# A change to a kernel

A Trainium2 kernel in raw Bass. Each change is traced through the code before it is run; then its result is given, and at the end why.

## The inputs

From the reference program:

~~~python
kernel_name = 'mk_xattn_seq_d4_seqx_r8_c4ca42'
~~~

The reference program's inputs, by name, type and shape:

~~~text
x: float32 [16, 256, 128]
ctx_768: float32 [16, 64, 96]
L0_xattn_pre_w1: float32 [96, 128]
L0_xattn_pre_w2: float32 [128, 128]
L0_xattn_norm_w: float32 [4, 128]
L0_xattn_in_proj_w: float32 [4, 512, 128]
L0_xattn_conv_w: float32 [4, 256, 4]
L0_xattn_conv_b: float32 [4, 256]
L0_xattn_x_proj_w: float32 [4, 40, 256]
L0_xattn_dt_proj_w: float32 [4, 256, 8]
L0_xattn_dt_proj_b: float32 [4, 256]
L0_xattn_A_log: float32 [4, 256, 16]
L0_xattn_D_param: float32 [4, 256]
L0_xattn_out_proj_w: float32 [4, 128, 256]
L0_xattn_final_norm_w: float32 [128]
L1_xattn_Wq: float32 [128, 1024]
L1_xattn_Wk: float32 [96, 1024]
L1_xattn_Wv: float32 [96, 1024]
L1_xattn_Wo: float32 [1024, 128]
L1_xattn_bo: float32 [128]
L1_xattn_gamma: float32 [128]
L1_xattn_beta: float32 [128]
L2_xattn_ln1_g: float32 [128]
L2_xattn_ln1_b: float32 [128]
L2_xattn_ln2_g: float32 [128]
L2_xattn_ln2_b: float32 [128]
L2_xattn_ln3_g: float32 [128]
L2_xattn_ln3_b: float32 [128]
L2_xattn_Wq1: float32 [128, 1024]
L2_xattn_Wk1: float32 [128, 1024]
L2_xattn_Wv1: float32 [128, 1024]
L2_xattn_Wo1: float32 [1024, 128]
L2_xattn_bo1: float32 [128]
L2_xattn_Wq2: float32 [128, 1024]
L2_xattn_Wk2: float32 [96, 1024]
L2_xattn_Wv2: float32 [96, 1024]
L2_xattn_Wo2: float32 [1024, 128]
L2_xattn_bo2: float32 [128]
L2_xattn_Wff1: float32 [128, 1024]
L2_xattn_bff1: float32 [1024]
L2_xattn_Wff2: float32 [512, 128]
L2_xattn_bff2: float32 [128]
L3_xattn_wq1: float32 [128, 1024]
L3_xattn_wk1: float32 [128, 1024]
L3_xattn_wv1: float32 [128, 1024]
L3_xattn_wo1: float32 [1024, 128]
L3_xattn_g1: float32 [128]
L3_xattn_b1: float32 [128]
L3_xattn_wq2: float32 [128, 1024]
L3_xattn_wk2: float32 [96, 1024]
L3_xattn_wv2: float32 [96, 1024]
L3_xattn_wo2: float32 [1024, 128]
L3_xattn_g2: float32 [128]
L3_xattn_b2: float32 [128]
L3_xattn_w_ff: float32 [128, 1024]
L3_xattn_b_ff: float32 [1024]
L3_xattn_w_out: float32 [512, 128]
L3_xattn_b_out: float32 [128]
L3_xattn_g3: float32 [128]
L3_xattn_b3: float32 [128]
~~~

## The kernel

This version passes the check below. Parts that the changes do not touch are left out, as marked.

~~~python
import concourse.bass as bass
from concourse import mybir
import numpy as np
from contextlib import ExitStack
F32 = mybir.dt.float32
BF16 = mybir.dt.bfloat16
ALU = mybir.AluOpType
ACT = mybir.ActivationFunctionType
AX = mybir.AxisListType
P = 128
NB = 16
SEQ = 256
CTX = 64
CD = 96
TOK = CTX + SEQ
# ... lines 16 to 18 left out
TAPS = 4
DTR = 8
GS = 4
# ... lines 22 to 26 left out
HEADS = 16
DH = 64
INNER = HEADS * DH
NCH = INNER // P
FF = 512
NT = SEQ // P
# ... lines 33 to 36 left out
def bcast(ap, at, n):
    dims = [list(x) for x in ap.ap]
    dims.insert(at, [0, n])
    return bass.AP(ap.tensor, ap.offset, dims)
def mamba(nc, sb, ps, sem, dram, hT, ident, ones_mean, eps):
# ... lines 42 to 54 left out
    lnv = sb("lnv", [P, TOK], F32)
    rstd = sb("rstd", [P, TOK], F32)
    hn = sb("hn", [P, TAPS - 1 + TOK], F32)
# ... lines 58 to 60 left out
    mx = sb("mx", [P, HALF, TOK], F32)
# ... lines 62 to 79 left out
    PY = [ps(4 + h) for h in range(HALF)]
# ... lines 81 to 105 left out
    with nc.Block() as block:
# ... lines 107 to 256 left out
            def a(out, in_, func, **kw):
                return nc.scalar.activation(out, in_, func, **kw)
# ... lines 259 to 385 left out
            def normed(n, b):
                dve.wait_ge(s["rstd"], n + 1 + 1)
                dve.wait_ge(s["z_mm"], n * 2 + 1)
                v.scalar_tensor_tensor(hn[:, TAPS - 1:], hT[:, bass.ds(b, 1), :].rearrange("p a b -> p (a b)"),
                                       vec[:, V_NORM:V_NORM + 1], rstd[:], ALU.mult, ALU.mult).then_inc(s["hn"], 1)
# ... lines 391 to 406 left out
            def residual(n, b):
                dve.wait_ge(s["out_mm"], n + 1 + 1)
                h = hT[:, bass.ds(b, 1), :].rearrange("p a b -> p (a b)")
                v.tensor_tensor(h, h, F1[:, :TOK], ALU.add).then_inc(s["res"], 1)
# ... lines 411 to 452 left out
        def _(gp):
# ... lines 454 to 505 left out
class Norm:
# ... lines 507 to 509 left out
        self.lnv = sb(f"lnv_{tag}", [P, cols], F32)
# ... lines 511 to 513 left out
        self.s = {k: sem(f"{tag}_{k}") for k in ("mean_mm", "xc", "sqx", "var_mm", "lnv", "rstd", "hn0", "hn")}
    def mean_mm(self, pe, n, out, x):
        pe.matmul(out, self.ones_mean[:], x, start=True, stop=True).then_inc(self.s["mean_mm"], 1)
    def centre(self, nc, dve, n, mean, x, cut):
        dve.wait_ge(self.s["mean_mm"], n + 1)
        dve.wait_ge(self.s["sqx"], n)
        nc.vector.tensor_tensor(cut(self.xc[:]), x, cut(mean), ALU.subtract).then_inc(self.s["xc"], 1)
# ... lines 521 to 523 left out
    def var_mm(self, pe, n, out):
        pe.wait_ge(self.s["sqx"], n + 1)
        pe.matmul(out, self.ones_mean[:], self.sqx[:], start=True, stop=True).then_inc(self.s["var_mm"], 1)
    def rsqrt(self, nc, act, n, var):
        act.wait_ge(self.s["var_mm"], n + 1)
        nc.scalar.activation(self.lnv[:], var, ACT.Ln, bias=self.eps[:, 0:1]).then_inc(self.s["lnv"], 1)
        act.wait_ge(self.s["lnv"], n + 1)
        act.wait_ge(self.s["hn0"], n)
        nc.scalar.activation(self.rstd[:], self.lnv[:], ACT.Exp, scale=-0.5).then_inc(self.s["rstd"], 1)
    def scale_shift(self, nc, dve, n, gamma, beta, out):
        dve.wait_ge(self.s["rstd"], n + 1)
        nc.vector.scalar_tensor_tensor(self.hn0[:], self.xc[:], gamma, self.rstd[:],
                                       ALU.mult, ALU.mult).then_inc(self.s["hn0"], 1)
        dve.wait_ge(self.s["hn0"], n + 1)
        nc.vector.tensor_scalar(out, self.hn0[:], beta, None, ALU.add).then_inc(self.s["hn"], 1)
# ... lines 539 to 545 left out
def x_of(hT, b):
    if isinstance(b, int):
        return hT[:, b, CTX:]
    return hT[:, bass.ds(b, 1), CTX:].rearrange("p a b -> p (a b)")
class Cross:
    def __init__(self, nc, ps, sem, hT, ident, ones_mean, eps, ctxT):
        self.nc, self.ps, self.hT, self.ident, self.ctxT = nc, ps, hT, ident, ctxT
# ... lines 553 to 559 left out
    def run(self, index, w, vecs, pre, post, has_bias, next_loads):
        nc, ps, s, hT, ctxT, ident = self.nc, self.ps, self.sem, self.hT, self.ctxT, self.ident
        n0 = index * NB
        with ExitStack() as ctx:
            def sb(name, shape, dt):
                return ctx.enter_context(nc.sbuf_tensor(f"{name}_x{index}", shape, dt))
# ... lines 566 to 569 left out
            ln = Norm(sb, norm_sem, "cn", SEQ, self.ones_mean, self.eps)
            hn = [sb(f"hn{q}", [P, SEQ], F32) for q in range(2)]
            G = sb("G", [CD, NCH, 2, P], F32)
            H = sb("H", [CD, 2, NCH, P], F32)
            cx = [sb(f"cx{q}", [CD, CTX], F32) for q in range(2)]
            M = [sb(f"M{q}", [P, HEADS * CTX], F32) for q in range(2)]
            VO = [sb(f"VO{q}", [P, NCH, P], F32) for q in range(2)]
            pb = [sb(f"pb{t}", [P, HEADS * CTX], F32) for t in range(NT)]
            mxr = [sb(f"mxr{t}", [P, HEADS], F32) for t in range(NT)]
            sm = [sb(f"sm{t}", [P, HEADS], F32) for t in range(NT)]
            rc = [sb(f"rc{t}", [P, HEADS], F32) for t in range(NT)]
            pT = sb("pT", [P, NCH, SEQ], F32)
            NM = ps(0)
            W = [ps(1), ps(2)]
            S = [ps(3), ps(4)]
            T = [ps(5), ps(6)]
            O = ps(7)
            def heads(ap):
                return ap.rearrange("p (h k) -> p h k", k=CTX)
            with nc.Block() as block:
                @block.sync
                def _(sp):
                    next_loads(sp)
                @block.tensor
                def _(pe):
# ... lines 595 to 603 left out
                    def gh(mm_sem, banks, lhsT, rhs, i):
                        for e in range(2):
                            for j in range(4):
                                c = 4 * i + j
                                mm = pe.matmul(banks[e][:CD, j * P:(j + 1) * P], lhsT[DH * e:DH * e + DH, c, :],
                                               rhs[DH * e:DH * e + DH, c, :], start=True, stop=True)
                            mm.then_inc(mm_sem, 1)
                    def m_mm(n, q):
                        pe.wait_ge(s["cx"], n + 1)
                        pe.wait_ge(s["vo_ev"], n * 2)
                        for h in range(HEADS):
                            mm = pe.matmul(W[h // 8][:, (h % 8) * CTX:(h % 8 + 1) * CTX], G[:, h // 2, h % 2, :],
# ... lines 616 to 618 left out
                    def vo_mm(n, q):
                        for f in range(2):
                            pe.wait_ge(s["m_ev"], n * 2 + (f + 1))
                            for e in range(2):
                                mm = pe.matmul(W[f][CTX * e:CTX * e + CTX, :], cx[q][:],
                                               H[:, e, f * 4:(f + 1) * 4, :].rearrange("p a b -> p (a b)"),
                                               start=True, stop=True)
                            mm.then_inc(s["vo_mm"], 1)
# ... lines 627 to 631 left out
                    def trans(n, t, first):
                        pe.wait_ge(s["pn"], n * 2 + (t + 1))
                        for f in range(2):
                            if not (first and t == 0):
                                pe.wait_ge(s["t_ev"], n * 4 + 2 * t + f - 1)
                            for c in range(4):
                                mm = pe.transpose(T[f][:, c * P:(c + 1) * P], pb[t][:, (f * 4 + c) * P:(f * 4 + c + 1) * P], ident[:])
                            mm.then_inc(s["t_mm"], 1)
                    def out(n, q):
                        pe.wait_ge(s["t_ev"], n * 4 + 4)
                        pe.wait_ge(s["vo_ev"], n * 2 + 2)
                        pe.wait_ge(s["res"], n)
                        for c in range(NCH):
                            mm = pe.matmul(O[:, :SEQ], VO[q][:, c, :], pT[:, c, :], start=(c == 0), stop=(c == NCH - 1))
                        mm.then_inc(s["o_mm"], 1)
# ... lines 647 to 676 left out
                def _(act):
                    a = nc.scalar.activation
                    def g_ev(i, banks):
                        for e in range(2):
                            act.wait_ge(s["g_mm"], index * 4 + 2 * i + e + 1)
                            a(G[:, 4 * i:4 * i + 4, e, :], banks[e][:CD, :].rearrange("p (a b) -> p a b", b=P),
                              ACT.Copy, scale=pre).then_inc(s["g_ev"], 1)
# ... lines 684 to 689 left out
                    def vo_ev(n, q, first):
                        if not first:
                            act.wait_ge(s["o_mm"], n - 1)
                        for f in range(2):
                            act.wait_ge(s["vo_mm"], n * 2 + (f + 1))
                            a(VO[q][:, f * 4:(f + 1) * 4, :].rearrange("p a b -> p (a b)"), W[f][:],
                              ACT.Copy).then_inc(s["vo_ev"], 1)
# ... lines 697 to 719 left out
                def _(dve):
                    v = nc.vector
                    def h_ev(i, banks):
                        for e in range(2):
                            dve.wait_ge(s["h_mm"], index * 4 + 2 * i + e + 1)
                            v.tensor_scalar(H[:, e, 4 * i:4 * i + 4, :].rearrange("p a b -> p (a b)"), banks[e][:CD, :],
                                            post, None, ALU.mult).then_inc(s["h_ev"], 1)
# ... lines 727 to 729 left out
                    def normed(n, q, first):
                        if not first:
                            dve.wait_ge(s["s_mm"], n * 4 - 4)
                        ln.scale_shift(nc, dve, n, vecs[:, 0:1], vecs[:, 1:2], hn[q][:])
                    def shifted(n, t, first):
                        for f in range(2):
                            dve.wait_ge(s["s_mm"], n * 4 + (2 * t + f + 1))
                            v.tensor_reduce(mxr[t][:, f * 8:(f + 1) * 8], heads(S[f][:]), AX.X, ALU.max).then_inc(s["mx"], 1)
                        if not first:
                            dve.wait_ge(s["t_mm"], n * 4 + (2 * t - 2))
                        for f in range(2):
                            dve.wait_ge(s["mx"], n * 4 + (2 * t + f + 1))
                            v.tensor_tensor(heads(pb[t][:, f * 512:(f + 1) * 512]), heads(S[f][:]),
                                            bcast(mxr[t][:, f * 8:(f + 1) * 8], 2, CTX), ALU.subtract).then_inc(s["sub"], 1)
                    def denominators(n, t):
                        dve.wait_ge(s["ex"], n * 2 + (t + 1))
                        v.tensor_reduce(sm[t][:], heads(pb[t][:]), AX.X, ALU.add).then_inc(s["sum"], 1)
                        dve.wait_ge(s["sum"], n * 2 + (t + 1))
                        v.reciprocal(rc[t][:], sm[t][:]).then_inc(s["rec"], 1)
                    def evacuate(n, t):
                        if t == 0:
                            dve.wait_ge(s["o_mm"], n)
                        for f in range(2):
                            dve.wait_ge(s["t_mm"], n * 4 + (2 * t + f + 1))
                            v.tensor_copy(pT[:, f * 4:(f + 1) * 4, t * P:(t + 1) * P],
                                          T[f][:].rearrange("p (c k) -> p c k", k=P)).then_inc(s["t_ev"], 1)
                    def residual(n, b):
                        dve.wait_ge(s["o_mm"], n + 1)
                        x = x_of(hT, b)
                        if has_bias:
                            v.scalar_tensor_tensor(x, O[:, :SEQ], vecs[:, 2:3], x, ALU.add, ALU.add).then_inc(s["res"], 1)
                        else:
                            v.tensor_tensor(x, O[:, :SEQ], x, ALU.add).then_inc(s["res"], 1)
                    def prologue(n, q):
                        ln.centre(nc, dve, n, NM[:, :SEQ], x_of(hT, 0), lambda z: z)
                        v.tensor_copy(cx[q][:], ctxT[:, 0:CTX]).then_inc(s["cx"], 1)
                        h_ev(0, T)
                        h_ev(1, W)
                        normed(n, q, True)
                    def step(n, b, q, first, last):
# ... lines 770 to 772 left out
                        if not first:
                            residual(n - 1, b - 1)
                        if not last:
                            ln.centre(nc, dve, n + 1, NM[:, :SEQ], x_of(hT, b + 1), lambda z: z)
                        denominators(n, 0)
                        shifted(n, 1, first)
                        if not last:
                            normed(n + 1, 1 - q, False)
# ... lines 781 to 783 left out
                        if last:
                            residual(n, b)
# ... lines 786 to 788 left out
                def _(gp):
                    def prologue(n, q):
                        pass
                    def step(n, b, q, first, last):
                        for t in range(NT):
                            gp.wait_ge(s["rec"], n * 2 + (t + 1))
                            gp.tensor_tensor(heads(pb[t][:]), heads(pb[t][:]), bcast(rc[t][:], 2, CTX),
                                             ALU.mult).then_inc(s["pn"], 1)
                    batches(gp, n0, prologue, step)
class SelfAttention:
    def __init__(self, nc, ps, sem, hT, ident, ones_mean, eps):
# ... lines 800 to 812 stand in the diff
            def norm_sem(name):
                if name not in self.norm_sem:
# ... lines 815 to 857 stand in the diff
                            for t in range(NT):
                                mm = pe.transpose(T[:, k * SEQ + t * P:k * SEQ + (t + 1) * P],
                                                  pb[h % 2][:, t, k * P:(k + 1) * P], ident[:])
# ... lines 861 to 1083 stand in the diff
    def __init__(self, nc, ps, sem, hT, ones_mean, eps):
        self.nc, self.ps, self.hT, self.ones_mean, self.eps = nc, ps, hT, ones_mean, eps
        self.sem = {k: sem("f_" + k) for k in ("up_mm", "gelu", "act", "out_mm", "res", "store")}
        self.norm_sem = {}
        self.make_sem = sem
    def run(self, index, w, vecs, out, next_loads):
        nc, ps, s, hT = self.nc, self.ps, self.sem, self.hT
        STEPS = NB // 2
        n0 = index * STEPS
        C2 = 2 * SEQ
        with ExitStack() as ctx:
            def sb(name, shape, dt):
                return ctx.enter_context(nc.sbuf_tensor(f"{name}_f{index}", shape, dt))
# ... lines 1097 to 1100 left out
            ln = Norm(sb, norm_sem, "fn", C2, self.ones_mean, self.eps)
            hn = sb("hn", [P, C2], F32)
            gl = [sb(f"gl{i}", [P, C2], F32) for i in range(2)]
            ff = [sb(f"ff{i}", [P, C2], F32) for i in range(2)]
            MEAN, VAR, OUT = ps(0), ps(1), ps(6)
            A, G = [ps(2), ps(3)], [ps(4), ps(5)]
            NC = FF // P
            def x_pair(m):
                return hT[:, bass.ds(m * 2, 2), CTX:]
# ... lines 1110 to 1117 left out
            with nc.Block() as block:
                @block.sync
                def _(sp):
                    next_loads(sp)
                    if out is not None:
                        def store(n, m, last):
                            sp.wait_ge(s["res"], n + 1)
# ... lines 1125 to 1128 left out
                def _(pe):
                    def mean(n, m):
                        pe.wait_ge(ln.s["xc"], n)
                        ln.mean_mm(pe, n, two(MEAN[:]), x_pair(m))
                    def var(n):
                        pe.wait_ge(ln.s["lnv"], n)
                        ln.var_mm(pe, n, VAR[:])
                    def up(n, c):
                        if c == 0:
                            pe.wait_ge(ln.s["hn"], n + 1)
                        else:
                            pe.wait_ge(s["act"], n * NC + (c - 1))
                        pe.matmul(A[c % 2][:], w["up"][:, c * P:(c + 1) * P], hn[:], start=True, stop=True)
                        pe.matmul(G[c % 2][:], w["up"][:, FF + c * P:FF + (c + 1) * P], hn[:],
# ... lines 1143 to 1168 left out
                def _(act):
# ... lines 1170 to 1189 left out
                def _(dve):
                    v = nc.vector
                    def normed(n):
                        dve.wait_ge(s["up_mm"], n * NC)
                        ln.scale_shift(nc, dve, n, vecs[:, 0:1], vecs[:, 1:2], hn[:])
# ... lines 1195 to 1213 left out
def prefix(nc, sb, ps, sem, dram, hT, ctxT, w1, w2, ones_mean, eps, ident, consts):
    s = {k: sem("p_" + k) for k in ("ctx", "x", "up_mm", "silu", "down_mm", "copy")}
    mid = sb("mid", [P, 2, 512], F32)
    with nc.Block() as block:
        @block.sync
        def _(sp):
# ... lines 1220 to 1226 left out
        def _(pe):
# ... lines 1228 to 1234 left out
        def _(act):
# ... lines 1236 to 1239 left out
        def _(dve):
# ... lines 1241 to 1248 left out
def final_norm(nc, sb, ps, sem, hT, weight, vec_sem, ones_mean, eps):
    s = {k: sem("n_" + k) for k in ("sq", "ms_mm", "lnv", "rstd", "x")}
    sq = sb("sq_n", [P, 2, SEQ], F32)
    lnv = sb("lnv_n", [P, 2, SEQ], F32)
    rstd = sb("rstd_n", [P, 2, SEQ], F32)
    MS = ps(0)
    with nc.Block() as block:
# ... lines 1256 to 1260 left out
        def _(pe):
            def step(m):
                pe.wait_ge(s["sq"], m + 1)
                pe.wait_ge(s["lnv"], m)
# ... lines 1265 to 1268 left out
        def _(act):
            def step(m):
                act.wait_ge(s["ms_mm"], m)
                nc.scalar.activation(sq[:], hT[:, bass.ds(m * 2, 2), CTX:], ACT.Square).then_inc(s["sq"], 1)
                act.wait_ge(s["ms_mm"], m + 1)
                nc.scalar.activation(lnv[:].rearrange("p a b -> p (a b)"), MS[:], ACT.Ln, bias=eps[:, 0:1]).then_inc(s["lnv"], 1)
                act.wait_ge(s["lnv"], m + 1)
                act.wait_ge(s["x"], m)
                nc.scalar.activation(rstd[:], lnv[:], ACT.Exp, scale=-0.5).then_inc(s["rstd"], 1)
# ... lines 1278 to 1280 left out
        def _(dve):
            def step(m):
                dve.wait_ge(s["rstd"], m + 1)
                x = hT[:, bass.ds(m * 2, 2), CTX:]
                nc.vector.scalar_tensor_tensor(x, x, weight, rstd[:], ALU.mult, ALU.mult).then_inc(s["x"], 1)
            dve.wait_ge(vec_sem, 16)
            steps(dve, step)
NVEC = 11
STAGES = [
    ("cross", "L1"), ("self", "L2a"), ("cross", "L2b"), ("ff", "L2c"),
    ("self", "L3a"), ("cross", "L3b"), ("ff", "L3c"),
]
def megakernel(nc, dram, out):
    ctx = ExitStack()
    with ctx:
        def sb(name, shape, dt):
            return ctx.enter_context(nc.sbuf_tensor(name, shape, dt))
        def sem(name):
            return ctx.enter_context(nc.semaphore(name))
        banks = [ctx.enter_context(nc.psum_tensor(f"bank{i}", [P, 512], F32)) for i in range(8)]
        def ps(i):
            return banks[i]
        hT = sb("hT", [P, NB, TOK], F32)
        ident = sb("ident", [P, P], F32)
# ... lines 1305 to 1307 left out
        vecs = sb("vecs", [P, 1 + len(STAGES) * NVEC], F32)
# ... lines 1309 to 1311 left out
        def stage_weights(k):
            kind, tag = STAGES[k]
            r = regions[k % 2]
            w = {"sem": wsems[k]}
            if kind == "ff":
                w["up"], w["down"] = r[:, 0, :], r[:, 1, 0:512].rearrange("p (c d) -> p c d", d=P)
                loads = [(r[:, 0, :], dram[tag + "_up"]), (r[:, 1, 0:512], dram[tag + "_down"])]
            elif kind == "cross":
                w["qT"] = r[:, 0, :].rearrange("p (c d) -> p c d", d=P)
                for i, x in ((1, "kT"), (2, "vT")):
                    w[x] = r[:, i, :NCH * CD].rearrange("p (c d) -> p c d", d=CD)
                w["o"] = r[:, 3, :].rearrange("p (c d) -> p c d", d=P)
# ... lines 1324 to 1332 stand in the diff
        def load_stage(k):
            def issue(sp):
                if k < len(STAGES):
                    for dst, src in stage_weights(k)[1]:
                        sp.dma_start(dst, src).then_inc(wsems[k], 16)
            return issue
        with ExitStack() as inner:
            def sbi(name, shape, dt):
                return inner.enter_context(nc.sbuf_tensor(name, shape, dt))
            w1 = sbi("w1", [CD, P], F32)
            w2 = sbi("w2", [P, P], F32)
            prefix(nc, sbi, ps, sem, dram, hT, ctxT, w1, w2, ones_mean, eps, ident, consts)
        with nc.Block() as block:
            @block.sync
            def _(sp):
                sp.dma_start(vecs[:], dram["vecs"]).then_inc(vec_sem, 16)
                load_stage(0)(sp)
        with ExitStack() as inner:
            def sbm(name, shape, dt):
                return inner.enter_context(nc.sbuf_tensor(name, shape, dt))
            mamba(nc, sbm, ps, sem, dram, hT, ident, ones_mean, eps)
        with ExitStack() as inner:
            def sbn(name, shape, dt):
                return inner.enter_context(nc.sbuf_tensor(name, shape, dt))
            final_norm(nc, sbn, ps, sem, hT, vecs[:, 0:1], vec_sem, ones_mean, eps)
        cross = Cross(nc, ps, sem, hT, ident, ones_mean, eps, ctxT)
        attend = SelfAttention(nc, ps, sem, hT, ident, ones_mean, eps)
        feed = FeedForward(nc, ps, sem, hT, ones_mean, eps)
        def stage_vecs(k):
            return vecs[:, 1 + k * NVEC:1 + (k + 1) * NVEC]
        w = [stage_weights(k)[0] for k in range(len(STAGES))]
        scale = DH ** -0.5
        cross.run(0, w[0], stage_vecs(0), 1.0, scale, True, load_stage(1))
        attend.run(0, w[1], stage_vecs(1), True, load_stage(2))
        cross.run(1, w[2], stage_vecs(2), scale, 1.0, True, load_stage(3))
        feed.run(0, w[3], stage_vecs(3), None, load_stage(4))
        attend.run(1, w[4], stage_vecs(4), False, load_stage(5))
        cross.run(2, w[5], stage_vecs(5), scale, 1.0, False, load_stage(6))
        feed.run(1, w[6], stage_vecs(6), out, load_stage(7))
def kernel(**inputs):
# ... lines 1373 to 1380 left out
    def chunks(a):
        return a.reshape(-1, P, a.shape[1]).transpose(1, 0, 2).reshape(P, -1)
    d = {
# ... lines 1384 to 1396 left out
                               m("A_log").reshape(LAYERS, HALF, P, NS).transpose(0, 2, 1, 3).reshape(LAYERS, P, HALF * NS)],
                              axis=2).reshape(LAYERS * P, NV),
        "ident": np.eye(P, dtype=np.float32),
    }
    sel = np.zeros((3, 2 * NS, 2 * NS, P), ml_dtypes.bfloat16)
    sel[:, np.arange(2 * NS), np.arange(2 * NS), :] = 1
    d["sel"] = sel.reshape(3 * 2 * NS, 2 * NS, P)
    columns = [m("final_norm_w")[:, None]]
    zero = np.zeros((P, 1), np.float32)
# ... lines 1406 to 1415 stand in the diff
        return g["L1_xattn_" + x]
    def n2(x):
# ... lines 1418 to 1434 stand in the diff
    d["vecs"] = np.concatenate(columns, axis=1)
    nc = _bacc.Bacc("TRN2", target_bir_lowering=False, num_devices=1)
    arrays = {"in_" + k: np.ascontiguousarray(v) for k, v in d.items()}
    dram = {k: nc.dram_tensor("in_" + k, arrays["in_" + k].shape, mybir.dt.from_np(arrays["in_" + k].dtype),
                              kind="ExternalInput").ap() for k in d}
    out = nc.dram_tensor("out_xT", (P, NB, SEQ), F32, kind="ExternalOutput").ap()
    megakernel(nc, dram, out)
    r = _run(nc, [arrays], core_ids=[0])
    return np.ascontiguousarray(r.results[0]["out_xT"].transpose(1, 2, 0))
~~~

## The check

Each version is built for the chip and then run in the instruction-level simulator with its race detector on. The run must end, and the outputs must be finite and agree with the reference within bounds. A version can fail by a data race, a semaphore race, a deadlock, NaN or inf, wrong values, a read of memory that it has not written, or a refusal by the build. The simulator fills memory that was never written with NaN and refuses most reads of bytes that still belong to an earlier tile.

## Change 1, to the kernel above

~~~diff
--- before.py
+++ after.py
@@ -800,13 +800,15 @@
         self.nc, self.ps, self.hT, self.ident = nc, ps, hT, ident
         self.ones_mean, self.eps = ones_mean, eps
         self.sem = {k: sem("s_" + k) for k in (
-            "qk_mm", "v_mm", "q_ev", "k_ev", "v_ev", "s_mm", "mx", "ex", "t_mm", "pt_ev", "pv_mm", "rec",
-            "o_ev", "ot_mm", "ot_ev", "out_mm", "res")}
+            "g_mm", "h_mm", "g_ev", "h_ev", "a_mm", "a_ev", "vo_mm", "vo_ev", "s_mm", "mx", "ex", "rec", "pn",
+            "t_mm", "pt_ev", "pv_mm", "res")}
         self.norm_sem = {}
         self.make_sem = sem
     def run(self, index, w, vecs, has_bias, next_loads):
         nc, ps, s, hT, ident = self.nc, self.ps, self.sem, self.hT, self.ident
         n0 = index * NB
+        QUADS = HEADS // 4
+        NVO = QUADS * NT
         with ExitStack() as ctx:
             def sb(name, shape, dt):
                 return ctx.enter_context(nc.sbuf_tensor(f"{name}_s{index}", shape, dt))
@@ -815,43 +817,57 @@
                     self.norm_sem[name] = self.make_sem(name)
                 return self.norm_sem[name]
             ln = Norm(sb, norm_sem, "sn", SEQ, self.ones_mean, self.eps)
-            hn = sb("hn", [P, SEQ], F32)
-            qT = [sb(f"qT{q}", [P, NCH, SEQ], F32) for q in range(2)]
-            kT = [sb(f"kT{q}", [P, NCH, SEQ], F32) for q in range(2)]
-            vv = [sb(f"vv{q}", [P, NT, INNER], F32) for q in range(2)]
+            hn = [sb(f"hn{q}", [P, SEQ], F32) for q in range(2)]
+            G = sb("G", [P, NCH, 2, P], F32)
+            H = sb("H", [P, NCH, 2, P], F32)
+            A = [sb(f"A{i}", [P, SEQ], F32) for i in range(2)]
+            VO = sb("VO", [P, NT, HEADS, P], F32)
             pb = [sb(f"pb{i}", [P, NT, SEQ], F32) for i in range(2)]
             pT = [sb(f"pT{i}", [P, NT, SEQ], F32) for i in range(2)]
             nmx = [sb(f"nmx{i}", [P, NT], F32) for i in range(4)]
-            sm = sb("sm", [P, NT, HEADS], F32)
-            rc = sb("rc", [P, NT, HEADS], F32)
-            ob = sb("ob", [P, NT, INNER], F32)
-            oT = sb("oT", [P, NCH, SEQ], F32)
+            sm = [sb(f"sm{i}", [P, NT], F32) for i in range(4)]
+            rc = [sb(f"rc{i}", [P, NT], F32) for i in range(2)]
             S = [ps(0), ps(1), ps(2)]
-            T = ps(3)
-            O = [ps(4), ps(5)]
-            G = [ps(6), ps(7)]
+            T, AB, VB = ps(3), ps(4), ps(5)
+            O = [ps(6), ps(7)]
             def s_of(h):
                 return 1 if h == HEADS - 1 else h % 3
             def back(h):
                 return next(d for d in range(1, HEADS) if s_of((h - d) % HEADS) == s_of(h))
+            VO_SLOTS = {2: 2, 3: 3, 7: 4, 8: 5, 11: 6, 12: 7, 14: 8, 15: 9}
             with nc.Block() as block:
                 @block.sync
                 def _(sp):
                     next_loads(sp)
                 @block.tensor
                 def _(pe):
+                    def gh(mm_sem, banks, lhsT, rhs, i):
+                        for e in range(2):
+                            for j in range(4):
+                                c = 4 * i + j
+                                mm = pe.matmul(banks[e][:, j * P:(j + 1) * P], lhsT[DH * e:DH * e + DH, c, :],
+                                               rhs[DH * e:DH * e + DH, c, :], start=True, stop=True)
+                            mm.then_inc(mm_sem, 1)
+                    def a_mm(n, q, h):
+                        pe.wait_ge(s["a_ev"], n * 16 + h)
+                        if h == 0:
+                            pe.wait_ge(ln.s["hn"], n + 1)
+                        pe.matmul(AB[:, :SEQ], G[:, h // 2, h % 2, :], hn[q][:], start=True, stop=True).then_inc(s["a_mm"], 1)
                     def scores(n, q, h, first):
                         if h >= back(h) or not first:
                             pe.wait_ge(s["ex"], n * 32 + 2 * (h - back(h) + 1))
-                        o, c = DH * (h % 2), h // 2
-                        pe.wait_ge(s["q_ev"], n * 8 + (c + 1))
-                        pe.wait_ge(s["k_ev"], n * 8 + (c + 1))
+                        pe.wait_ge(s["a_ev"], n * 16 + (h + 1))
                         for t in range(NT):
-                            mm = pe.matmul(S[s_of(h)][:, t * SEQ:(t + 1) * SEQ], qT[q][o:o + DH, c, t * P:(t + 1) * P],
-                                           kT[q][o:o + DH, c, :], start=True, stop=True)
+                            mm = pe.matmul(S[s_of(h)][:, t * SEQ:(t + 1) * SEQ], hn[q][:, t * P:(t + 1) * P],
+                                           A[h % 2][:], start=True, stop=True)
                         mm.then_inc(s["s_mm"], 1)
+                    def vo_mm(n, q, i):
+                        pe.wait_ge(s["vo_ev"], n * NVO + i)
+                        c = i // NT * 2
+                        pe.matmul(VB[:], hn[q][:, (i % NT) * P:(i % NT + 1) * P],
+                                  H[:, c:c + 2].rearrange("p c e k -> p (c e k)"), start=True, stop=True).then_inc(s["vo_mm"], 1)
                     def trans(n, h, free):
-                        pe.wait_ge(s["ex"], n * 32 + (2 * h + 2))
+                        pe.wait_ge(s["pn"], n * 32 + (2 * h + 2))
                         if free:
                             pe.wait_ge(s["pt_ev"], n * 16 + h)
                         for k in range(NT):
@@ -861,223 +877,184 @@
                         mm.then_inc(s["t_mm"], 1)
                     def pv(n, q, h):
                         pe.wait_ge(s["pt_ev"], n * 16 + (h + 1))
+                        if h % 4 == 0:
+                            pe.wait_ge(s["vo_ev"], n * NVO + (h // 4 + 1) * NT)
                         if h == 0:
-                            pe.wait_ge(s["v_ev"], n * 4 + 4)
-                        if h % 8 == 0:
-                            pe.wait_ge(s["o_ev"], n * 4 + 2 * (h // 8))
-                        for t in range(NT):
-                            for k in range(NT):
-                                mm = pe.matmul(O[t][:, (h % 8) * DH:(h % 8 + 1) * DH], pT[h % 2][:, k, t * P:(t + 1) * P],
-                                               vv[q][:, k, h * DH:(h + 1) * DH], start=(k == 0), stop=(k == NT - 1))
+                            pe.wait_ge(s["res"], n)
+                        for k in range(NT):
+                            mm = pe.matmul(O[q][:, :SEQ], VO[:, k, h, :], pT[h % 2][:, k, :],
+                                           start=(h == 0 and k == 0), stop=(h == HEADS - 1 and k == NT - 1))
                         mm.then_inc(s["pv_mm"], 1)
-                    def ot_mm(n, f, t, g):
-                        pe.wait_ge(s["o_ev"], n * 4 + (2 * f + t + 1))
-                        for c in range(4):
-                            mm = pe.transpose(G[g][:, c * P:(c + 1) * P], ob[:, t, (4 * f + c) * P:(4 * f + c + 1) * P], ident[:])
-                        mm.then_inc(s["ot_mm"], 1)
-                    def out(n):
-                        pe.wait_ge(s["ot_ev"], n * 4 + 4)
-                        for c in range(NCH):
-                            mm = pe.matmul(G[0][:, :SEQ], w["o"][:, c, :], oT[:, c, :], start=(c == 0), stop=(c == NCH - 1))
-                        mm.then_inc(s["out_mm"], 1)
-                    def qk(n, c):
-                        pe.wait_ge(ln.s["hn"], n + 1)
-                        if c >= 2:
-                            pe.wait_ge(s["k_ev"], n * 8 + (c - 1))
-                        for i, name in enumerate(("q", "k")):
-                            mm = pe.matmul(G[c % 2][:, i * SEQ:(i + 1) * SEQ], w[name][:, c * P:(c + 1) * P], hn[:],
-                                           start=True, stop=True)
-                        mm.then_inc(s["qk_mm"], 1)
-                    def v_mm(n, i):
-                        k, f = i // 2, i % 2
-                        if i >= 2:
-                            pe.wait_ge(s["v_ev"], n * 4 + (i - 1))
-                        pe.matmul(G[i % 2][:], hn[:, k * P:(k + 1) * P], w["v"][:, f * 512:(f + 1) * 512],
-                                  start=True, stop=True).then_inc(s["v_mm"], 1)
                     def prologue(n, q):
-                        ln.mean_mm(pe, n, G[1][:, :SEQ], x_of(hT, 0))
-                        ln.var_mm(pe, n, G[1][:, SEQ:])
-                        for c in range(NCH):
-                            qk(n, c)
-                        pe.wait_ge(s["q_ev"], n * 8 + 8)
-                        pe.wait_ge(s["k_ev"], n * 8 + 8)
-                        for i in range(4):
-                            v_mm(n, i)
+                        ln.mean_mm(pe, n, VB[:, :SEQ], x_of(hT, 0))
+                        gh(s["g_mm"], S[0:2], w["kT"], w["qT"], 0)
+                        gh(s["g_mm"], (S[2], AB), w["kT"], w["qT"], 1)
+                        gh(s["h_mm"], (T, O[0]), w["vT"], w["o"], 0)
+                        ln.var_mm(pe, n, VB[:, SEQ:])
+                        pe.wait_ge(s["g_ev"], index * 4 + 1)
+                        gh(s["h_mm"], (O[1], S[0]), w["vT"], w["o"], 1)
+                        pe.wait_ge(s["g_ev"], index * 4 + 4)
+                        a_mm(n, q, 0)
+                        pe.wait_ge(s["h_ev"], index * 4 + 4)
                         scores(n, q, 0, True)
+                        a_mm(n, q, 1)
+                        for i in range(NT):
+                            vo_mm(n, q, i)
                         scores(n, q, 1, True)
+                        a_mm(n, q, 2)
                     def step(n, b, q, first, last):
                         for h in range(HEADS):
                             if h + 2 < HEADS:
                                 scores(n, q, h + 2, first)
                             elif not last:
                                 scores(n + 1, 1 - q, h + 2 - HEADS, False)
+                            if h + 3 < HEADS:
+                                a_mm(n, q, h + 3)
+                            elif not last:
+                                a_mm(n + 1, 1 - q, h + 3 - HEADS)
                             trans(n, h, not (first and h == 0))
+                            i = VO_SLOTS.get(h, None)
+                            if i is not None:
+                                if i < NVO:
+                                    if i == 4 and not last:
+                                        pe.wait_ge(ln.s["lnv"], n + 2)
+                                    vo_mm(n, q, i)
+                                elif not last:
+                                    vo_mm(n + 1, 1 - q, i - NVO)
                             if h:
                                 pv(n, q, h - 1)
                             elif not first:
                                 pv(n - 1, 1 - q, HEADS - 1)
-                            if h == 1 and not first:
-                                pe.wait_ge(s["v_ev"], n * 4 + 4)
-                                ot_mm(n - 1, 1, 0, 0)
-                                ot_mm(n - 1, 1, 1, 1)
-                            if h == 2 and not first:
-                                out(n - 1)
-                            if h == 2 and not last:
-                                pe.wait_ge(s["v_ev"], n * 4 + 4)
-                                pe.wait_ge(s["ot_ev"], n * 4)
-                                ln.mean_mm(pe, n + 1, G[1][:, :SEQ], x_of(hT, b + 1))
-                            if h == 3 and not last:
-                                ln.var_mm(pe, n + 1, G[1][:, SEQ:])
-                            if 5 <= h < 13 and not last:
-                                if h == 5:
-                                    pe.wait_ge(s["res"], n)
-                                qk(n + 1, h - 5)
-                            if h == 13:
-                                if last:
-                                    pe.wait_ge(s["res"], n)
-                                else:
-                                    pe.wait_ge(s["q_ev"], n * 8 + 16)
-                                    pe.wait_ge(s["k_ev"], n * 8 + 16)
-                                ot_mm(n, 0, 0, 0)
-                                ot_mm(n, 0, 1, 1)
-                            if h >= 14 and not last:
-                                if h == 14:
-                                    pe.wait_ge(s["ot_ev"], n * 4 + 2)
-                                v_mm(n + 1, 2 * (h - 14))
-                                v_mm(n + 1, 2 * (h - 14) + 1)
+                            if h == 4 and not last:
+                                pe.wait_ge(s["vo_ev"], n * NVO + 4)
+                                ln.mean_mm(pe, n + 1, VB[:, :SEQ], x_of(hT, b + 1))
+                            if h == 5 and not last:
+                                ln.var_mm(pe, n + 1, VB[:, SEQ:])
                         if last:
                             pv(n, q, HEADS - 1)
-                            pe.wait_ge(s["ot_ev"], n * 4 + 2)
-                            ot_mm(n, 1, 0, 0)
-                            ot_mm(n, 1, 1, 1)
-                            out(n)
                     pe.wait_ge(w["sem"], w["count"])
                     batches(pe, n0, prologue, step)
                 @block.scalar
                 def _(act):
                     a = nc.scalar.activation
-                    def q_ev(n, q, c):
-                        act.wait_ge(s["qk_mm"], n * 8 + (c + 1))
-                        a(qT[q][:, c, :], G[c % 2][:, :SEQ], ACT.Copy, scale=DH ** -0.5).then_inc(s["q_ev"], 1)
-                    def v_ev(n, q, i):
-                        act.wait_ge(s["v_mm"], n * 4 + (i + 1))
-                        k, f = i // 2, i % 2
-                        a(vv[q][:, k, f * 512:(f + 1) * 512], G[i % 2][:], ACT.Copy).then_inc(s["v_ev"], 1)
-                    def ot_ev(n, f):
-                        if f == 0:
-                            act.wait_ge(s["out_mm"], n)
-                        for t in range(NT):
-                            act.wait_ge(s["ot_mm"], n * 4 + (2 * f + t + 1))
-                            a(oT[:, 4 * f:4 * f + 4, t * P:(t + 1) * P], G[t][:].rearrange("p (c k) -> p c k", k=P),
-                              ACT.Copy).then_inc(s["ot_ev"], 1)
+                    def g_ev(i, banks):
+                        for e in range(2):
+                            act.wait_ge(s["g_mm"], index * 4 + 2 * i + e + 1)
+                            a(G[:, 4 * i:4 * i + 4, e, :], banks[e][:].rearrange("p (a b) -> p a b", b=P),
+                              ACT.Copy, scale=DH ** -0.5).then_inc(s["g_ev"], 1)
+                    def a_ev(n, h, first):
+                        act.wait_ge(s["a_mm"], n * 16 + (h + 1))
+                        if not first:
+                            act.wait_ge(s["s_mm"], n * 16 + (h - 1))
+                        a(A[h % 2][:], AB[:, :SEQ], ACT.Copy).then_inc(s["a_ev"], 1)
+                    def vo_ev(n, i, first):
+                        act.wait_ge(s["vo_mm"], n * NVO + (i + 1))
+                        quad, k = i // NT, i % NT
+                        if not first:
+                            act.wait_ge(s["pv_mm"], n * 16 - 16 + 4 * (quad + 1))
+                        a(VO[:, k, 4 * quad:4 * quad + 4, :].rearrange("p a b -> p (a b)"), VB[:], ACT.Copy).then_inc(s["vo_ev"], 1)
                     def expo(n, h, free):
                         act.wait_ge(s["mx"], n * 16 + (h + 1))
                         if free:
                             act.wait_ge(s["t_mm"], n * 16 + (h - 1))
                         for t in range(NT):
                             a(pb[h % 2][:, t, :], S[s_of(h)][:, t * SEQ:(t + 1) * SEQ], ACT.Exp, bias=nmx[h % 4][:, t:t + 1],
-                              accum_out=sm[:, t, h:h + 1]).then_inc(s["ex"], 1)
+                              accum_out=sm[h % 4][:, t:t + 1]).then_inc(s["ex"], 1)
                     def prologue(n, q):
                         ln.square(nc, act, n)
-                        ln.rsqrt(nc, act, n, G[1][:, SEQ:])
-                        for c in range(NCH):
-                            q_ev(n, q, c)
-                        for i in range(4):
-                            v_ev(n, q, i)
+                        g_ev(0, S[0:2])
+                        g_ev(1, (S[2], AB))
+                        ln.rsqrt(nc, act, n, VB[:, SEQ:])
+                        a_ev(n, 0, True)
+                        a_ev(n, 1, True)
+                        for i in range(NT):
+                            vo_ev(n, i, True)
                         expo(n, 0, False)
+                        a_ev(n, 2, False)
                     def step(n, b, q, first, last):
                         for h in range(HEADS):
                             if h + 1 < HEADS:
                                 expo(n, h + 1, not (first and h == 0))
                             elif not last:
                                 expo(n + 1, 0, True)
-                            if h == 1 and not first:
-                                ot_ev(n - 1, 1)
-                            if h == 2 and not last:
+                            if h + 3 < HEADS:
+                                a_ev(n, h + 3, False)
+                            elif not last:
+                                a_ev(n + 1, h + 3 - HEADS, False)
+                            i = VO_SLOTS.get(h, None)
+                            if i is not None:
+                                if i < NVO:
+                                    vo_ev(n, i, first)
+                                elif not last:
+                                    vo_ev(n + 1, i - NVO, False)
+                            if h == 4 and not last:
                                 ln.square(nc, act, n + 1)
-                            if h == 3 and not last:
-                                ln.rsqrt(nc, act, n + 1, G[1][:, SEQ:])
-                            if 5 <= h < 13 and not last:
-                                q_ev(n + 1, 1 - q, h - 5)
-                            if h == 13:
-                                ot_ev(n, 0)
-                            if h >= 14 and not last:
-                                if h == 14 and not first:
-                                    act.wait_ge(s["pv_mm"], n * 16)
-                                v_ev(n + 1, 1 - q, 2 * (h - 14))
-                                v_ev(n + 1, 1 - q, 2 * (h - 14) + 1)
-                        if last:
-                            ot_ev(n, 1)
+                            if h == 6 and not last:
+                                ln.rsqrt(nc, act, n + 1, VB[:, SEQ:])
                     nc.scalar.preload_act_table_set("natural_log_exp_and_others")
                     batches(act, n0, prologue, step)
                 @block.vector
                 def _(dve):
                     v = nc.vector
-                    def k_ev(n, q, c):
-                        dve.wait_ge(s["q_ev"], n * 8 + (c + 1))
-                        v.tensor_copy(kT[q][:, c, :], G[c % 2][:, SEQ:]).then_inc(s["k_ev"], 1)
+                    def h_ev(i, banks):
+                        for e in range(2):
+                            dve.wait_ge(s["h_mm"], index * 4 + 2 * i + e + 1)
+                            v.tensor_copy(H[:, 4 * i:4 * i + 4, e, :],
+                                          banks[e][:].rearrange("p (a b) -> p a b", b=P)).then_inc(s["h_ev"], 1)
                     def maximum(n, h):
                         dve.wait_ge(s["s_mm"], n * 16 + (h + 1))
                         v.tensor_reduce(nmx[h % 4][:], S[s_of(h)][:].rearrange("p (t k) -> p t k", k=SEQ), AX.X, ALU.max,
                                         negate=True).then_inc(s["mx"], 1)
+                    def divide(n, h):
+                        dve.wait_ge(s["ex"], n * 32 + (2 * h + 2))
+                        v.reciprocal(rc[h % 2][:], sm[h % 4][:]).then_inc(s["rec"], 1)
+                        dve.wait_ge(s["rec"], n * 16 + (h + 1))
+                        for t in range(NT):
+                            v.tensor_scalar(pb[h % 2][:, t, :], pb[h % 2][:, t, :], rc[h % 2][:, t:t + 1], None,
+                                            ALU.mult).then_inc(s["pn"], 1)
                     def pt_ev(n, h, free):
                         dve.wait_ge(s["t_mm"], n * 16 + (h + 1))
                         if free:
                             dve.wait_ge(s["pv_mm"], n * 16 + (h - 1))
                         v.tensor_copy(pT[h % 2][:].rearrange("p a b -> p (a b)"), T[:]).then_inc(s["pt_ev"], 1)
-                    def o_ev(n, f, free):
-                        dve.wait_ge(s["ex"], n * 32 + 16 * (f + 1))
-                        v.reciprocal(rc[:, :, 8 * f:8 * f + 8], sm[:, :, 8 * f:8 * f + 8]).then_inc(s["rec"], 1)
-                        dve.wait_ge(s["pv_mm"], n * 16 + 8 * (f + 1))
-                        dve.wait_ge(s["rec"], n * 2 + (f + 1))
-                        for t in range(NT):
-                            if f == 1:
-                                dve.wait_ge(s["ot_mm"], n * 4 + 2)
-                            elif free:
-                                dve.wait_ge(s["ot_mm"], n * 4 + (t - 3))
-                            v.tensor_tensor(ob[:, t, 512 * f:512 * f + 512].rearrange("p (h d) -> p h d", d=DH),
-                                            O[t][:].rearrange("p (h d) -> p h d", d=DH),
-                                            bcast(rc[:, t, 8 * f:8 * f + 8], 2, DH), ALU.mult).then_inc(s["o_ev"], 1)
-                    def residual(n, b):
-                        dve.wait_ge(s["out_mm"], n + 1)
+                    def residual(n, b, q):
+                        dve.wait_ge(s["pv_mm"], n * 16 + 16)
                         x = x_of(hT, b)
                         if has_bias:
-                            v.scalar_tensor_tensor(x, G[0][:, :SEQ], vecs[:, 2:3], x, ALU.add, ALU.add).then_inc(s["res"], 1)
+                            v.scalar_tensor_tensor(x, O[q][:, :SEQ], vecs[:, 2:3], x, ALU.add, ALU.add).then_inc(s["res"], 1)
                         else:
-                            v.tensor_tensor(x, G[0][:, :SEQ], x, ALU.add).then_inc(s["res"], 1)
-                    def normed(n):
-                        dve.wait_ge(s["v_mm"], n * 4)
-                        ln.scale_shift(nc, dve, n, vecs[:, 0:1], vecs[:, 1:2], hn[:])
+                            v.tensor_tensor(x, O[q][:, :SEQ], x, ALU.add).then_inc(s["res"], 1)
+                    def normed(n, q, first):
+                        if not first:
+                            dve.wait_ge(s["vo_mm"], n * NVO - NVO)
+                        ln.scale_shift(nc, dve, n, vecs[:, 0:1], vecs[:, 1:2], hn[q][:])
                     def prologue(n, q):
-                        ln.centre(nc, dve, n, G[1][:, :SEQ], x_of(hT, 0), lambda z: z)
-                        normed(n)
-                        for c in range(NCH):
-                            k_ev(n, q, c)
+                        ln.centre(nc, dve, n, VB[:, :SEQ], x_of(hT, 0), lambda z: z)
+                        h_ev(0, (T, O[0]))
+                        h_ev(1, (O[1], S[0]))
+                        normed(n, q, True)
                         maximum(n, 0)
                         maximum(n, 1)
+                        divide(n, 0)
                     def step(n, b, q, first, last):
                         for h in range(HEADS):
                             if h + 2 < HEADS:
                                 maximum(n, h + 2)
                             elif not last:
                                 maximum(n + 1, h + 2 - HEADS)
+                            if h + 1 < HEADS:
+                                divide(n, h + 1)
+                            elif not last:
+                                divide(n + 1, 0)
                             pt_ev(n, h, not (first and h < 2))
-                            if h == 0 and not first:
-                                o_ev(n - 1, 1, True)
-                            if h == 2:
-                                if not first:
-                                    residual(n - 1, b - 1)
-                                if not last:
-                                    ln.centre(nc, dve, n + 1, G[1][:, :SEQ], x_of(hT, b + 1), lambda z: z)
+                            if h == 2 and not first:
+                                residual(n - 1, b - 1, 1 - q)
                             if h == 4 and not last:
-                                normed(n + 1)
-                            if 5 <= h < 13 and not last:
-                                k_ev(n + 1, 1 - q, h - 5)
-                            if h == 8:
-                                o_ev(n, 0, not first)
+                                ln.centre(nc, dve, n + 1, VB[:, :SEQ], x_of(hT, b + 1), lambda z: z)
+                            if h == 7 and not last:
+                                normed(n + 1, 1 - q, False)
                         if last:
-                            o_ev(n, 1, True)
-                            residual(n, b)
+                            residual(n, b, q)
                     dve.wait_ge(w["sem"], w["count"])
                     batches(dve, n0, prologue, step)
 class FeedForward:
@@ -1324,9 +1301,10 @@
                 loads = [(r[:, 0, :], dram[tag + "_qT"]), (r[:, 1, :NCH * CD], dram[tag + "_kT"]),
                          (r[:, 2, :NCH * CD], dram[tag + "_vT"]), (r[:, 3, :], dram[tag + "_o"])]
             else:
-                w["q"], w["k"], w["v"] = r[:, 0, :], r[:, 1, :], r[:, 2, :]
-                w["o"] = r[:, 3, :].rearrange("p (c d) -> p c d", d=P)
-                loads = [(r[:, i, :], dram[f"{tag}_{x}"]) for i, x in enumerate("qkvo")]
+                names = ("qT", "kT", "vT", "o")
+                for i, x in enumerate(names):
+                    w[x] = r[:, i, :].rearrange("p (c d) -> p c d", d=P)
+                loads = [(r[:, i, :], dram[f"{tag}_{x}"]) for i, x in enumerate(names)]
             w["count"] = 16 * len(loads)
             return w, loads
         wsems = [sem(f"w_{tag}") for _, tag in STAGES]
@@ -1406,10 +1384,8 @@
     def vectors(gamma, beta, bias, wide=None):
         columns.extend([gamma[:, None], beta[:, None], zero if bias is None else bias[:, None]])
         columns.append(np.zeros((P, NVEC - 3), np.float32) if wide is None else wide.reshape(NVEC - 3, P).T)
-    def cross_weights(tag, q, k, v, o):
+    def attention_weights(tag, q, k, v, o):
         d[tag + "_qT"], d[tag + "_kT"], d[tag + "_vT"], d[tag + "_o"] = chunks(q.T), chunks(k.T), chunks(v.T), chunks(o)
-    def self_weights(tag, q, k, v, o):
-        d[tag + "_q"], d[tag + "_k"], d[tag + "_v"], d[tag + "_o"] = q, k, v, chunks(o)
     def ff_weights(tag, up, down):
         d[tag + "_up"], d[tag + "_down"] = up, chunks(down)
     def n1(x):
@@ -1418,17 +1394,17 @@
         return g["L2_xattn_" + x]
     def n3(x):
         return g["L3_xattn_" + x]
-    cross_weights("L1", n1("Wq"), n1("Wk"), n1("Wv"), n1("Wo"))
+    attention_weights("L1", n1("Wq"), n1("Wk"), n1("Wv"), n1("Wo"))
     vectors(n1("gamma"), n1("beta"), n1("bo"))
-    self_weights("L2a", n2("Wq1"), n2("Wk1"), n2("Wv1"), n2("Wo1"))
+    attention_weights("L2a", n2("Wq1"), n2("Wk1"), n2("Wv1"), n2("Wo1"))
     vectors(n2("ln1_g"), n2("ln1_b"), n2("bo1"))
-    cross_weights("L2b", n2("Wq2"), n2("Wk2"), n2("Wv2"), n2("Wo2"))
+    attention_weights("L2b", n2("Wq2"), n2("Wk2"), n2("Wv2"), n2("Wo2"))
     vectors(n2("ln2_g"), n2("ln2_b"), n2("bo2"))
     ff_weights("L2c", n2("Wff1"), n2("Wff2"))
     vectors(n2("ln3_g"), n2("ln3_b"), n2("bff2"), n2("bff1"))
-    self_weights("L3a", n3("wq1"), n3("wk1"), n3("wv1"), n3("wo1"))
+    attention_weights("L3a", n3("wq1"), n3("wk1"), n3("wv1"), n3("wo1"))
     vectors(n3("g1"), n3("b1"), None)
-    cross_weights("L3b", n3("wq2"), n3("wk2"), n3("wv2"), n3("wo2"))
+    attention_weights("L3b", n3("wq2"), n3("wk2"), n3("wv2"), n3("wo2"))
     vectors(n3("g2"), n3("b2"), None)
     ff_weights("L3c", n3("w_ff"), n3("w_out"))
     vectors(n3("g3"), n3("b3"), n3("b_out"), n3("b_ff"))
~~~

### Trace

1. Hunks, in order.
- Semaphores of `SelfAttention`: projection names go; `g_mm/h_mm/g_ev/h_ev/a_mm/a_ev/vo_mm/vo_ev/pn` arrive, `res` and `rec` stay. `QUADS`=4, `NVO`=8.
- SBUF: `qT/kT/vv/ob/oT` go; `G`, `H`, `A[2]`, `VO`, `hn[2]`, `sm[4]`, `rc[2]` arrive.
- PSUM: `S`=0..2, `T`=3, `AB`=4, `VB`=5, `O`=6,7.
- PE: `gh`, `a_mm`, new `scores`, `vo_mm`, `trans` on `pn`, `pv` into `O[q]` with a `res` wait; new prologue and step.
- ACT: `g_ev`, `a_ev`, `vo_ev`, `expo` into `sm[h % 4]`.
- DVE: `h_ev`, `divide`, `residual` from `O[q]`, `normed` into `hn[q]`.
- Weights: self stages now load `qT,kT,vT,o` as chunks; host helpers renamed.

2. Space and operands. Per partition, `G` and `H` take 8 KiB each, `VO` 2·16·128·4 = 16 KiB, `A` 2 KiB; the removed `qT`, `kT` and `vv` alone took 48 KiB, so growth is negative. `gh` uses lhsT and rhs on the same 64 partitions and writes 4·128 = 512 fp32, one bank. `H[:, c:c + 2]` flattens to 512 contiguous columns. All PSUM readers are ACT or DVE. Nothing illegal is visible.

3. Weights: who writes `w["kT"]` and the rest? `loads` has four entries and `w["count"]` is 64; PE and DVE both wait for it. The host writes the same four names through `attention_weights`. ACT reads only PSUM derived from them. The names agree.

4. Prologue banks. `gh` for g fills S0, S1, S2, AB; for h it fills T, O0, then O1, S0. Is S0 overwritten early? The second h group follows `pe.wait_ge(s["g_ev"], index * 4 + 1)`, which is the copy of S0. `a_mm(0)` into AB follows `g_ev` ≥ `index*4+4`; `scores(0)` into S0 follows `h_ev` ≥ `index*4+4`. VB: `var_mm` waits `sqx`, itself behind `xc`, so `centre` has read the mean. `vo_mm(0)` follows `a_mm(0)`'s `hn` wait, hence `rstd` and `lnv`. These uses are ordered.

5. Prologue progress, n=0. DVE: centre, four `h_ev`, `normed`; PE then passes `hn` ≥ 1. `a_ev(0)` releases `scores(0)` and `a_mm(1)`; `a_ev(1)` and two `vo_ev` follow; `scores(1)` and `a_mm(2)` issue. `maximum(0)`, `expo(0)`, `divide(0)` follow, and `a_ev(2)` needs `s_mm` ≥ 1. It runs through.

6. A and S reuse. `a_ev(h)` rewrites `A[h%2]` after `s_mm` ≥ 16n+h−1, which is `scores(h-2)`. For S, head 15 sits in bank 1: `back(15)`=2, `back(0)`=4, `back(1)`=2. `scores(n+1,1)` thus waits for `ex` through head 15 of n, issued by ACT at its h=14. No overlap there.

7. Softmax buffers. `divide(h)` waits both `ex` of h, scales `pb[h%2]` and raises `pn` twice; `trans` waits 32n+2h+2. `expo(h+2)` waits `t_mm` ≥ 16n+h+1. `sm[h%4]` returns four heads later, by which time `rec` preceded `pn` and `t_mm`. The reciprocal-to-scale dependence on DVE has its `rec` wait, as the Trainium skill's Vector engine page requires for a same-engine read after write.

8. VB in a step: slots give i=2,3 at h=2,3; mean at h=4 after `vo_ev` ≥ 8n+4; i=4 at h=7 after `lnv` ≥ n+2, and ACT issues that `rsqrt` at h=6, before its `vo_ev(4)`. Slots 8 and 9 serve batch n+1 after `normed(n+1)` at h=7. For rewriting `hn[q]`, `normed` waits only on `vo_mm`, while `scores(n-1,15)` is later on PE; but DVE has already passed `maximum(n-1,15)`, which waited `s_mm`. Ordered.

9. `O[q]` and `res`: can the new wait in `pv` be met? `if h == 0: pe.wait_ge(s["res"], n)` asks for the residual of batch n−1. PE reaches `pv(n,q,0)` at step h=1 (`if h: pv(n, q, h - 1)`). For n=0 it asks for 0 and passes. DVE runs `residual(n - 1, b - 1, 1 - q)` at h=2, as the last call for that head.

10. Run n=1 with index 0.
- PE h=0: `scores(1,2)`, `a_mm(1,3)`, `trans(1,0)`, `pv(0,·,15)`; `pv_mm` reaches 16.
- PE h=1: `scores(1,3)`, `a_mm(1,4)`, `trans(1,1)`, then `pv(1,q,0)`, whose wait needs `res` ≥ 1.
- DVE h=0: `maximum(1,2)`, `divide(1,1)`, `pt_ev(1,0)`. h=1: `maximum(1,3)`, `divide(1,2)`, then `pt_ev(1,1)`, which needs `pv_mm` ≥ 16 and gets it.
- DVE h=2: `maximum(1,4)` waits `s_mm` ≥ 1·16+5 = 21.

`scores` issued so far on PE: 16 for batch 0 and heads 0 to 3 of batch 1, so `s_mm` stops at 20. Head 4's scores are the first call of PE step h=2, behind the blocked `pv(1,q,0)`.

11. Is there a way round? `res` is raised only by `residual`; the first raise (batch 0) sits after `maximum(1,4)`, `divide(1,3)` and `pt_ev(1,2)` in DVE order. `pt_ev(1,2)` would need `t_mm` ≥ 19, also from PE step h=2. DVE is a strict FIFO by the Trainium skill's TensorE page, and PE's matmuls stay in program order; the LDWEIGHTS pull-ahead does not issue `scores` past a semaphore wait in the stream. The initial value of `res` is zero for index 0. ACT cannot help: it raises neither `s_mm` nor `res`. The cycle is PE on `res` ≥ 1, DVE on `s_mm` ≥ 21.

12. `batches` is not printed, so its loop form is unseen. The printed arguments, with `residual(n - 1, b - 1, ...)` under `not first`, `n0 = index * NB` and n+1 for the next batch, fix n as the running batch count and the wait at exactly one residual too many. Both banks alternate by q, but the wait takes no account of that.

13. Remaining place, the end: the last `pv(n,q,15)` precedes `residual(n,b,q)`, in order. Batch 0 shows no race or unwritten read in the printed lines. The forecast is a stall in batch 1 of the first self-attention stage, certain on every schedule: deadlock.

Verdict before the run: it deadlocks (chance of passing: 3 in 100).

### Result

The version deadlocked.

~~~text
DeadlockException: Deadlock detected!
simulate(): machine quiescent with 14 timeline(s) still parked — deadlock:
  Core 0: PE waits for DVE, DVE waits for PE.
  The program has branches, so an instruction said to be still to come may never run.
  Core 0: PE is stuck at I-5417 (Matmult, kernel.py:885): s_res (Sem203) is 0 and must be >= 1. DVE I-7346 (TensorScalarPtr, kernel.py:1024) would add 1, but comes 9 instructions after I-7322, where DVE is stuck; 7 more instructions would add to it.
  Core 0: DVE is stuck at I-7322 (TensorReduce, kernel.py:1006): s_s_mm (Sem195) is 20 and must be >= 21. PE I-5374 (Matmult, kernel.py:861) adds 1 on each pass of its loop, and PE is stuck in that loop at I-5417; 109 more instructions would add to it.
  Core 0: ACT is stuck at I-6571 (EventSemaphore, just before kernel.py:949): s_a_mm (Sem191) is 21 and must be >= 22. PE I-5376 (Matmult, kernel.py:855) adds 1 on each pass of its loop, and PE is stuck in that loop at I-5417; 108 more instructions would add to it.
  Core 0: PL is stuck at I-7989 (EventSemaphore, just before kernel.py:795): barrier_Pool_Activation_PE_DVE_SP_gather (Sem96) is 1 and must be >= 4. SP I-8901 (Drain, just before kernel.py:1315) would add 1, but comes 5 instructions after I-7987, where SP is 
~~~

## Trying a fix

Steps 9 to 12 found it: PE holds s_res 0 against 1 in `pv(1,q,0)`, DVE holds s_s_mm 20 against 21 in `maximum(1,4)`. `O[q]` needs only the residual of batch n-2, so the wait must be `n - 1`, guarded by `first`, known in `step`.

~~~diff
--- before.py
+++ after.py
@@ -880,6 +880,4 @@
                         if h % 4 == 0:
                             pe.wait_ge(s["vo_ev"], n * NVO + (h // 4 + 1) * NT)
-                        if h == 0:
-                            pe.wait_ge(s["res"], n)
                         for k in range(NT):
                             mm = pe.matmul(O[q][:, :SEQ], VO[:, k, h, :], pT[h % 2][:, k, :],
@@ -922,4 +920,6 @@
                                 elif not last:
                                     vo_mm(n + 1, 1 - q, i - NVO)
+                            if h == 1 and not first:
+                                pe.wait_ge(s["res"], n - 1)
                             if h:
                                 pv(n, q, h - 1)
~~~

Batch 1 now asks for zero residuals and later batches for one raised in the previous DVE step, before anything PE blocks, so the cycle is gone. The unwaited `res` increment follows the counted ones on DVE. The first batch has fresh banks after `h_ev`. Following the VB, A, S and softmax waits across batches shows no second cycle; left-out `batches` and the numerics of the fused weights are the remaining risk. Chance of passing: 87 in 100.

The patched version passed the check.

The run confirms that `n - 1` breaks the cycle and that the orderings of later batches hold in the simulator; the patched version was not run on a chip. It cures the fault, undoing no part of the change and keeping both `O` banks. The new wait adds no order: `pt_ev(n, 0)`, which `pv` already awaits, follows the residual of batch n−2 in DVE order. No run tested the patch without that wait. No printed line shows another place to mend.

## Why change 1 failed

The rule comes from the code: a wait's increment must not sit behind work that the waiting engine issues later. With two banks, a wait need only ask for the last use of the same bank. Before the change, PE took its `res` wait at h=5 (at h=13 in the last batch), when the scores that DVE needs ahead of its h=2 residual were already issued.

A chip would hang too: DVE is FIFO and matmuls keep program order (the Trainium skill's TensorE page), and its hang guide lists unsatisfiable waits as a cause. Not run on a chip.

The trace in hindsight. The forecast of a deadlock was right, and by the real cause. Step 10 decided it, and step 11 closed the ways round it.

Recounted: 48 KiB for `qT`, `kT` and `vv`; `back` values 2, 4 and 2; `t_mm` ≥ 19 for `pt_ev(1,2)`; `pv_mm` ≥ 16 for `pt_ev(1,1)`.

Step 12 rested on the unprinted `batches`; the message agrees with its reading that n is 1 here. The first run left the orderings of steps 6 to 8 untested for later batches. The patched version ran through those batches and passed, so the check found no second fault behind the first.

To carry over. When a rewrite adds or moves a wait, locate the increment's place in the other engine's order and check that no wait before it needs, directly or through a third engine, work that the waiting engine issues only after the new wait. Here a `res` wait at h=1 met its increment at h=2, behind scores not yet issued. Where the buffer has two banks, count the wait for the bank's own last use, one batch further back.
